# A change to a kernel

A Trainium2 kernel in raw Bass. Each change is traced through the code before it is run; then its result is given, and at the end why.

## The inputs

The reference program's inputs, by name, type and shape:

~~~text
x: float32 [64, 64, 128]
ctx_1024: float32 [64, 64, 128]
mask_BxS2_fk1: float32 [64, 64]
mask_BxS2_ik0: int32 [64, 64]
L0_xattn_Wq: float32 [128, 1024]
L0_xattn_Wk: float32 [128, 1024]
L0_xattn_Wv: float32 [128, 1024]
L0_xattn_Wo: float32 [1024, 128]
L0_ffn_rW1: float32 [128, 512]
L0_ffn_rb1: float32 [512]
L0_ffn_rW2: float32 [512, 512]
L0_ffn_rb2: float32 [512]
L0_ffn_rW3: float32 [512, 8]
L0_ffn_rb3: float32 [8]
L0_ffn_eW1: float32 [8, 128, 512]
L0_ffn_eb1: float32 [8, 512]
L0_ffn_eW2: float32 [8, 512, 128]
L0_ffn_eb2: float32 [8, 128]
L1_xattn_q_w: float32 [128, 128]
L1_xattn_q_b: float32 [128]
L1_xattn_k_w: float32 [128, 128]
L1_xattn_k_b: float32 [128]
L1_xattn_v_w: float32 [128, 128]
L1_xattn_v_b: float32 [128]
L1_ffn_kernel: bfloat16 [128, 128]
L1_ffn_input_scale: float32 [1]
L1_ffn_kernel_scale: float32 [1]
L1_ffn_bias: bfloat16 [128]
L2_xattn_Wq: float32 [128, 128]
L2_xattn_bq: float32 [128]
L2_xattn_Wk: float32 [128, 128]
L2_xattn_bk: float32 [128]
L2_xattn_Wv: float32 [128, 128]
L2_xattn_bv: float32 [128]
L2_xattn_Wo: float32 [128, 128]
L2_xattn_bo: float32 [128]
L2_ffn_router_w: float32 [8, 128]
L2_ffn_w1: float32 [8, 512, 128]
L2_ffn_b1: float32 [8, 512]
L2_ffn_w2: float32 [8, 128, 512]
L2_ffn_b2: float32 [8, 128]
L3_xattn_q_w: float32 [128, 128]
L3_xattn_q_b: float32 [128]
L3_xattn_k_w: float32 [128, 128]
L3_xattn_k_b: float32 [128]
L3_xattn_v_w: float32 [128, 128]
L3_xattn_v_b: float32 [128]
L3_xattn_o_w: float32 [128, 128]
L3_xattn_o_b: float32 [128]
L3_ffn_router_w: float32 [8, 128]
L3_ffn_experts_bias: float32 [8]
L3_ffn_w1: float32 [8, 128, 256]
L3_ffn_w3: float32 [8, 128, 256]
L3_ffn_w2: float32 [8, 256, 128]
L3_ffn_sw1: float32 [1, 128, 256]
L3_ffn_sw3: float32 [1, 128, 256]
L3_ffn_sw2: float32 [1, 256, 128]
~~~

## The kernel

This version passes the check below. Parts that the changes do not touch are left out, as marked.

~~~python
import itertools
from contextlib import ExitStack
import numpy as np
import concourse.bass as bass
from concourse import mybir
F32 = mybir.dt.float32
F32R = mybir.dt.float32r
BF16 = mybir.dt.bfloat16
U32 = mybir.dt.uint32
I32 = mybir.dt.int32
ALU = mybir.AluOpType
ACT = mybir.ActivationFunctionType
# ... lines 13 to 30 left out
GROUPS = {
# ... lines 32 to 54 left out
    "route": [("route_lower", [P, P], BF16), ("route_ones", [P, P], BF16),
# ... lines 56 to 93 left out
        self.banks = stack.enter_context(nc.psum_tensor("banks", [P, 8 * 512], F32))
        self.bank = [self.banks[:, 512 * n:512 * n + 512] for n in range(8)]
# ... lines 96 to 157 left out
    for _ in range(NEWTON_STEPS):
# ... lines 159 to 171 left out
    for _ in itertools.islice(links, count):
# ... lines 173 to 175 left out
def normalize(core, u, out, rstd, sem, k=1, c=0):
# ... lines 177 to 182 left out
def allocate(core, names, stack=None):
    for group in names:
        core.groups[group] = GROUPS[group]
        core.loaded[group] = core.sem("loaded_" + group)
        core.loads[group] = DMA_INC * len(GROUPS[group])
# ... lines 188 to 191 left out
        for name, _, _ in GROUPS[group]:
# ... lines 193 to 195 left out
        for name, shape, _ in GROUPS[group]:
# ... lines 197 to 220 left out
def wide_attention(core, later):
# ... lines 222 to 225 left out
    with ExitStack() as stack:
# ... lines 227 to 252 left out
        v_made, v_taken = sem("v_made"), sem("v_taken")
# ... lines 254 to 258 left out
        s_bank, p_bank, t_bank, o_bank = core.bank[0:2], core.bank[2:4], core.bank[4:6], core.bank[6:8]
# ... lines 260 to 268 left out
        with nc.Block() as block:
# ... lines 270 to 329 left out
            def _(dve):
# ... lines 331 to 348 left out
                def between(step, place):
# ... lines 350 to 374 left out
                    if 18 <= step < 22 and place == 3:
                        part = slice(8 * (step - 18), 8 * (step - 17))
                        nc.vector.tensor_scalar(w["minus_huge"][:, part], w["mask_i_rows"][:, part], 0.0, MASKED, ALU.is_gt, ALU.mult)
# ... lines 378 to 381 left out
                def body(s):
# ... lines 383 to 418 left out
                    if p.inside(TILES):
                        for n in range(2):
                            dve.wait_ge(k_made, p.at(2, 1 + n))
                            at = 4 * (p.off % 2) + 2 * n
                            nc.vector.tensor_copy(k_t[p.off // 2 % 2][:, at:at + 2].rearrange("p f t -> p (f t)"), p_bank[n][:]
# ... lines 424 to 428 left out
            def _(act):
# ... lines 430 to 434 left out
                def body(s):
# ... lines 436 to 454 left out
                    if e.inside(TILES):
# ... lines 456 to 460 left out
                        for n in range(2):
                            act.wait_ge(v_made, e.at(2, 1 + n))
                            nc.scalar.copy(v[:, n].rearrange("p f d -> p (f d)"), p_bank[n][:]).then_inc(v_taken, 1)
                    if p.inside(TILES):
                        for n in range(2):
                            act.wait_ge(q_made, p.at(2, 1 + n))
                            at = 4 * (p.off % 2) + 2 * n
                            nc.scalar.copy(q_t[p.off // 2 % 2][:, at:at + 2].rearrange("p f t -> p (f t)"), p_bank[n][:]
# ... lines 469 to 484 left out
            def _(pe):
# ... lines 486 to 495 left out
                def body(s):
# ... lines 497 to 511 left out
                    if e.inside(TILES):
# ... lines 513 to 520 left out
                            for g in range(4):
                                ins = nc.tensor.transpose(t_bank[n][:, g * P:(g + 1) * P],
                                                          probs[e.parity][:, 4 * n + g].rearrange("p h k -> p (h k)"), w["ident"][:])
                            ins.then_inc(pt_made, 1)
                        for n in range(2):
                            if p.inside(TILES):
                                pe.wait_ge(k_taken, p.at(2, -1 + n))
                            elif n == 0:
                                pe.wait_ge(k_taken, 2 * TILES)
                                pe.wait_ge(v_taken, e.at(2, 0))
                            for row in range(2):
                                h2 = row ^ n
                                ins = nc.tensor.matmul(p_bank[n][half(row), :], ctx_m[e.off // 2 % slots][:, e.off % 2, half(n)],
                                                       w["wide_wv"][:, h2 * 512:(h2 + 1) * 512], start=True, stop=True)
                            ins.then_inc(v_made, 1)
                    if p.inside(TILES):
                        q = halved_step(p if p.off % 2 == 0 else p.minus(1))
                        pe.wait_ge(high_taken, q.at(1, 1))
                        pe.wait_ge(low_taken, q.at(1, 1))
                        for n in range(2):
                            if e.inside(TILES):
                                pe.wait_ge(v_taken, e.at(2, 1 + n))
                            elif p.past(1):
                                pe.wait_ge(k_taken, p.at(2, -1 + n))
                            at = 4 * (p.off % 2) + 2 * n
                            if p.off == 0 and n == 0:
                                pe.wait_ge(split_low, 1)
                            project(p_bank[n], (at, at + 1), wq_high, wq_low, x_high, x_low, q_made)
                    if d.inside(TILES):
                        arrived(core, pe, "wide_later")
                        pe.wait_ge(ht_taken, d.at(2, 2))
                        for g in range(PAIRS):
                            ins = nc.tensor.matmul(o_bank[0][:, 0:P], heads_t[:, g], w["wide_wo"][:, g], start=(g == 0),
                                                   stop=(g == PAIRS - 1))
                        ins.then_inc(made_y, 1)
                    if p.inside(TILES):
                        pe.wait_ge(ctx_high_ready, q.at(1, 1))
                        pe.wait_ge(ctx_low_ready, q.at(1, 1))
                        for n in range(2):
                            pe.wait_ge(q_taken, p.at(2, 1 + n))
                            at = 4 * (p.off % 2) + 2 * n
                            if p.off == 0 and n == 0:
                                pe.wait_ge(split_low, 2)
                            project(p_bank[n], (at, at + 1), wk_high, wk_low, ctx_high, ctx_low, k_made)
                    if e.inside(TILES):
                        pe.wait_ge(pt_taken, e.at(2, 2))
                        pe.wait_ge(v_taken, e.at(2, 2))
                        if d.inside(TILES):
                            pe.wait_ge(added, d.at(1, 1))
                        pe.sem_inc(settled, 1)
                        for f in range(PAIRS):
                            for h2 in range(2):
                                for n in range(2):
                                    rows = half(h2 ^ n)
                                    ins = nc.tensor.matmul(o_bank[n][half(h2), f * SEQ:(f + 1) * SEQ], v[rows, n, f],
                                                           probs_t[rows, f, half(n)], start=True, stop=True)
                        ins.then_inc(headed, 1)
                    if s.off % 2 == 0 and s.inside(TILES):
                        q = halved_step(s)
                        pe.wait_ge(xhat_ready, q.at(1, 1))
                        if e.inside(TILES):
                            pe.wait_ge(pt_taken, e.at(2, 1))
                        elif q.past(1):
                            pe.wait_ge(low_taken, q.at(1, 0))
                        for t in range(2):
                            ins = nc.tensor.transpose(t_bank[0][:, t * P:(t + 1) * P], xhat[:, t], w["ident"][:])
                        ins.then_inc(xt_made, 1)
                pipelined(pe, TILES, LAG, body, 8)
def keep_warm(core, bank, n):
# ... lines 590 to 595 stand in the diff
    span = slice(at, at + 2) if isinstance(at, int) else bass.ds(at, 2)
    return buffer[:, span, :]
def narrow_attention(core, name, over_keys, masked_keys, later=(), early=True):
    nc, w, args = core.nc, core.w, core.args
    hd = D // HEADS
    scale = hd ** -0.5
    projects = name != "attn1"
    flat = "p t c -> p (t c)"
    LAG = 4 if over_keys else 5
    def stages(s):
        return s.minus(LAG), s.minus(4), s.minus(3), s.minus(2), s.minus(1)
    with ExitStack() as stack:
        sb = lambda n, shape, dt=F32: core.sb(f"{name}_{n}", shape, dt, stack)
        sem = lambda n: core.stage_sem(f"{name}_{n}")
        ctx = [sb(f"ctx{n}", [P, 2, P]) for n in range(4)]
        shift = sb("shift", [P, TILES])
        xhat = [sb(f"xhat{n}", [P, 2, P]) for n in range(2)]
        x_t = sb("x_t", [P, 2 * P])
        row_t = [sb(f"row_t{n}", [P, 2, P]) for n in range(2)]
        col_t = [sb(f"col_t{n}", [P, 2 * P]) for n in range(2)]
        col_bd = sb("col_bd", [P, 4, 2 * P])
        top = sb("top", [P, 4, 8])
        probs = [sb(f"probs{n}", [P, 2, HEADS, SEQ]) for n in range(2)]
        inverse = sb("inverse", [P, 2 * HEADS])
        based = [sb(f"based{n}", [P, 2, P]) for n in range(2)]
        constant = sb("constant", [P, P])
        if over_keys:
            prepare_parts = [sb(f"prepare{n}", [P, P]) for n in range(3)]
            prepare_link = sem("prepare_link")
        if masked_keys:
            mask_stage = [sb(f"mask_stage{n}", [P, 2, SEQ], BF16) for n in range(2)]
        if over_keys:
            probs_t = [sb(f"probs_t{n}", [P, PAIRS, P]) for n in range(2)]
            v_bd = [sb(f"v_bd{n}", [P, 2, 2, PAIRS, 2, hd + 1]) for n in range(2)]
            heads = sb("heads", [P, 2, P])
            heads_t = sb("heads_t", [P, 2, P])
        else:
            halves = sb("halves", [P, 2, HEADS, SEQ // 2])
            total = sb("total", [P, 2 * HEADS])
            v_biased = [sb(f"v_biased{n}", [P, 2, P]) for n in range(2)]
            v_bd = [sb(f"v_bd{n}", [P, 2, PAIRS, 2, 2, hd]) for n in range(2)]
            heads_t = sb("heads_t", [P, 2, 2, P])
            rows_w = sb("rows_w", [P, 2, 2, 2, P])
        ctx_landed = [sem(f"ctx_landed{n}") for n in range(4)]
        zeroed, weighted, const_made, const_ready = sem("zeroed"), sem("weighted"), sem("const_made"), sem("const_ready")
        norm_ready = sem("norm_ready")
        xhat_ready, xt_made, xt_taken = sem("xhat_ready"), sem("xt_made"), sem("xt_taken")
        projected, qk_taken, spread = sem("projected"), sem("qk_taken"), sem("spread")
        mask_staged = sem("mask_staged")
        scored, topped, shifted, exped = sem("scored"), sem("topped"), sem("shifted"), sem("exped")
        v_made, v_taken = sem("v_made"), sem("v_taken")
        pt_made, pt_taken, headed = sem("pt_made"), sem("pt_taken"), sem("headed")
        halved, summed, inverted, scaled, normed = sem("halved"), sem("summed"), sem("inverted"), sem("scaled"), sem("normed")
        ht_made, ht_taken, made_y = sem("ht_made"), sem("ht_taken"), sem("made_y")
        based_ready, added, duo_stats_made = sem("based_ready"), sem("added"), sem("duo_stats_made")
        s_bank = core.bank[0:4]
        pt_bank = core.bank[4:6]
        p_bank = core.bank[6]
        h_bank = core.bank[7] if over_keys else core.bank[4]
        y_bank = core.bank[7]
        y_of = lambda t: y_bank[:, 256 + t * P:256 + (t + 1) * P]
        row_w, col_w = (name + "_wq", name + "_wk") if over_keys else (name + "_wk", name + "_wq")
        row_b, col_b = (name + "_bq", name + "_bk") if over_keys else (name + "_bk", name + "_bq")
        with nc.Block() as block:
            @block.sync
            def _(sp):
                def body(s):
                    if s.inside(DUOS):
                        slot = s.off % 4
# ... lines 665 to 677 left out
            def _(pool):
# ... lines 679 to 699 left out
                def spread_columns(u):
                    if masked_keys:
                        if u.past(2):
                            pool.wait_ge(scored, u.at(1, -1))
                        nc.gpsimd.tensor_copy(mask_stage[u.parity][:], duo_of(w["minus_huge"], u)).then_inc(mask_staged, 1)
# ... lines 705 to 751 left out
            def _(dve):
# ... lines 753 to 818 left out
                def bias_values(b):
# ... lines 820 to 822 left out
                    nc.vector.tensor_tensor(
                        v_biased[b.parity][:], p_bank[:, 0:256].rearrange("p (t c) -> p t c", t=2),
                        w[name + "_bv"][:].unsqueeze(1).to_broadcast([P, 2, P]), ALU.add).then_inc(v_taken, 1)
# ... lines 826 to 870 left out
            def _(act):
                arrived(core, act, name)
                act.wait_ge(norm_ready, 1)
                def body(s):
# ... lines 875 to 880 left out
                    if p.inside(DUOS):
                        act.wait_ge(xt_made, p.at(1, 1))
                        nc.scalar.copy(x_t[:], p_bank[:, 0:256]).then_inc(xt_taken, 1)
# ... lines 884 to 888 left out
                    def take_probs(t):
                        for n in range(2):
# ... lines 891 to 893 left out
                            nc.scalar.copy(probs_t[t][:, 4 * n:4 * n + 4].rearrange("p f q -> p (f q)"), pt_bank[n][:]
# ... lines 895 to 897 left out
                    if p.inside(DUOS):
# ... lines 899 to 901 left out
                        nc.scalar.activation(col_t[p.parity][:], p_bank[:, 256:512], ACT.Identity, bias=w[col_b][:, 0:1]
                                             ).then_inc(qk_taken, 1)
                        nc.scalar.activation(row_t[p.parity][:].rearrange(flat), p_bank[:, 0:256], ACT.Identity,
# ... lines 905 to 916 left out
                    if b.inside(DUOS):
                        if over_keys:
# ... lines 919 to 923 left out
                            for h2 in range(2):
                                rows = slice(SEQ * h2, SEQ * h2 + SEQ)
                                ins = nc.scalar.copy(
                                    v_bd[b.parity][rows, :, :, :, h2, 0:hd].rearrange("p t b f d -> p (t b f) d"),
                                    p_bank[rows, 0:256].rearrange("p (n d) -> p n d", d=hd))
                            ins.then_inc(v_taken, 1)
# ... lines 930 to 935 left out
            def _(pe):
# ... lines 937 to 940 left out
                keep_warm(core, s_bank[3], 10)
# ... lines 942 to 970 left out
                def x_back(u):
                    pe.wait_ge(xhat_ready, u.at(1, 1))
                    if u.past(2):
                        pe.wait_ge(v_taken, u.at(1, -1))
                    if u.past(1):
                        pe.wait_ge(qk_taken, u.at(2, 0))
                    for t in range(2):
                        ins = nc.tensor.transpose(p_bank[:, t * P:(t + 1) * P], xhat[u.parity][:, t], w["ident"][:])
                    ins.then_inc(xt_made, 1)
                def probs_back(u, t):
                    pe.wait_ge(exped, u.at(2, 1 + t))
                    for n in range(2):
# ... lines 983 to 986 left out
                        for g in range(4):
                            f = 4 * n + g
                            ins = nc.tensor.transpose(pt_bank[n][:, g * P:g * P + P],
# ... lines 990 to 1008 left out
                def project(u):
# ... lines 1010 to 1013 left out
                    nc.tensor.matmul(p_bank[:, 256:512], w[col_w][:], cols, start=True, stop=True)
                    nc.tensor.matmul(p_bank[:, 0:256], w[row_w][:], rows, start=True, stop=True).then_inc(projected, 1)
                def values(u):
# ... lines 1017 to 1019 left out
                    elif u.past(1):
                        pe.wait_ge(v_taken, u.at(1, 0))
                    context = ctx[u.off % 4]
                    for t in range(2):
                        if not over_keys:
                            ins = nc.tensor.matmul(p_bank[:, t * P:(t + 1) * P], context[:, t], w[name + "_wv"][:],
                                                   start=True, stop=True)
                            continue
                        for b in range(2):
                            for h2 in range(2):
                                at = (2 * t + b) * SEQ
                                ins = nc.tensor.matmul(p_bank[half(h2), at:at + SEQ], context[:, t, half(b)],
                                                       w[name + "_wv"][:, half(h2)], start=True, stop=True)
                    ins.then_inc(v_made, 1)
                def attend(u, t):
                    if t == 0:
                        pe.wait_ge(v_taken, u.at(1, 1))
# ... lines 1037 to 1064 left out
                def body(s):
# ... lines 1066 to 1082 left out
                    if s.i is None and s.off == 1:
                        keep_warm(core, s_bank[3], 4)
# ... lines 1085 to 1089 left out
                    if s.i is None and s.off == 2:
                        keep_warm(core, core.bank[5], 4)
                    if b.inside(DUOS) and not over_keys:
                        keep_warm(core, core.bank[5], 3)
# ... lines 1094 to 1144 left out
def fp8_product(core):
    nc, w = core.nc, core.w
    with ExitStack() as stack:
# ... lines 1148 to 1165 left out
        with nc.Block() as block:
# ... lines 1167 to 1281 left out
            def _(pe):
# ... lines 1283 to 1297 left out
                keep_warm(core, core.bank[4], 12)
# ... lines 1299 to 1312 left out
def sparse_experts(core, name, out=None):
# ... lines 1314 to 1325 left out
    with ExitStack() as stack:
# ... lines 1327 to 1339 left out
        before = sb("before", [P, 2, (TILES + 1) * EXPERTS], BF16)
# ... lines 1341 to 1399 left out
        with nc.Block() as block:
# ... lines 1401 to 1653 left out
            def _(pe):
# ... lines 1655 to 1679 left out
                keep_warm(core, core.bank[0], 6)
# ... lines 1681 to 1689 left out
                nc.tensor.matmul(rank_bank[:, at], w["route_lower"][:], chosen[:], start=False, stop=True)
# ... lines 1691 to 1694 left out
                for q in range(UNITS):
# ... lines 1696 to 1703 left out
                    keep_warm(core, core.bank[0], 10 if q == UNITS - 1 else 3)
# ... lines 1705 to 1711 left out
                        nc.tensor.transpose(turn_bank[b % 2][:, 0:P], x_rows[b % GATHERS][:], w["ident"][:]).then_inc(turned, 1)
                    if items(n - TO_HIDDEN):
                        m = n - TO_HIDDEN
                        pe.wait_ge(turn_taken, m + 1)
                        pe.wait_ge(staged_w, m + 1)
                        if m >= DEEP:
                            pe.wait_ge(hid_ready, m - DEEP + 1)
                        for f in range(nf):
                            ins = nc.tensor.matmul(hid_bank[m % DEEP][:, f * P:(f + 1) * P], staged[m % STAGED][:, f * P:(f + 1) * P],
                                                   xb_t[m % DEEP][:], start=True, stop=True)
                        ins.then_inc(hid_made, 1)
                    if items(n - TO_OUTPUT):
                        m = n - TO_OUTPUT
                        pe.wait_ge(hid_ready, m + 1)
                        if m >= 2:
                            pe.wait_ge(y_taken, m - 1)
                        for f in range(nf):
                            at = w2_at + f * P
                            ins = nc.tensor.matmul(y_bank[m % 2][:, 0:P], hidden[m % DEEP][:, f], staged[m % STAGED][:, at:at + P],
                                                   start=(f == 0), stop=(f == nf - 1))
                        ins.then_inc(y_made, 1)
ROW = P + 4
QUAD = 4
QUADS = TILES // QUAD
SLOT_SPACE = EXPERTS * TOKENS + BLOCKS * P
CLEARS = 8
class Dispatch:
    def __init__(self, core, stack):
        sb = lambda n, shape, dt=F32: core.sb("moe3_" + n, shape, dt, stack)
        self.xhat = sb("xhat", [P, TILES, ROW])
        self.x_t = sb("x_t", [P, UNITS, UTOK])
        self.logits = [sb(f"logits{n}", [P, QUAD, EXPERTS]) for n in range(2)]
        self.match = sb("match", [P, QUAD, EXPERTS])
        self.best = sb("best", [P, 2, QUAD])
        self.first = sb("first", [P, QUAD])
        self.one_hot = [sb(f"one_hot{n}", [P, 2, QUAD, EXPERTS]) for n in range(2)]
        self.chosen = [sb(f"chosen{n}", [P, QUAD, EXPERTS], BF16) for n in range(2)]
        self.tally = sb("tally", [P, EXPERTS])
        self.seen = [sb(f"seen{n}", [P, EXPERTS], BF16) for n in range(2)]
        self.ranks = sb("ranks", [P, QUAD, EXPERTS])
        self.placed = sb("placed", [P, 2, QUAD, EXPERTS])
        self.pos = sb("pos", [P, 2, QUAD])
        self.slot = sb("slot", [P, 2, TILES], U32)
        self.apart = sb("apart", [P, TILES])
        self.shift = sb("dispatch_shift", [P, TILES])
        self.slotted = core.sem("moe3_slotted")
        self.sent = [core.sem(f"moe3_sent{n}") for n in range(QUAD)]
        self.bumped = core.sem("moe3_bumped")
    def send(self, core, pool, g, k, after):
        nc = core.nc
        tiles = slice(QUAD * g, QUAD * g + QUAD)
        pool.wait_ge(self.slotted, g + 1)
        if k == 1:
            for t in range(QUAD):
                pool.wait_ge(self.sent[t], after * DMA_INC)
            nc.gpsimd.tensor_copy(self.xhat[:, tiles, P].bitcast(U32), core.w["route_dest"][:, 1, tiles]).then_inc(self.bumped, 1)
            pool.wait_ge(self.bumped, g + 2)
        for t in range(QUAD):
            at = QUAD * g + t
            nc.gpsimd.indirect_dma_start(
                core.rows, bass.IndirectOffsetOnAxis(ap=self.slot[:, k, at:at + 1], axis=0), self.xhat[:, at], None
            ).then_inc(self.sent[t], DMA_INC)
SHARED_FIRST = 26
TAKEN_EARLY = 15
LOADS = 16
def attention_into_experts(core, d, out):
    nc, w, args = core.nc, core.w, core.args
    name = "attn3"
    hd = D // HEADS
# ... lines 1781 to 1786 stand in the diff
    w2_at = 2 * hid_cols
    first_e = 1
    results = nc.dram_tensor("moe3_results", (2 * TOKENS + SLOT_SPACE, D), F32).ap()
    by_token = lambda ap: ap.rearrange("(p t) c -> p t c", p=P)
    with ExitStack() as stack:
        sb = lambda n, shape, dt=F32: core.sb(f"{name}_{n}", shape, dt, stack)
        sem = lambda n: core.stage_sem(f"{name}_{n}")
        until_back = core.sb("moe3_until_back", [P, 2 * TILES * P], F32, stack)
        y_in = until_back[:].rearrange("p (k t c) -> p k t c", k=2, c=P)
        ctx = [sb(f"ctx{n}", [P, 2, P]) for n in range(4)]
        shift = sb("shift", [P, TILES])
        xhat = [sb(f"xhat{n}", [P, 2, P]) for n in range(2)]
        x_t = sb("x_t", [P, 2 * P])
        row_t = [sb(f"row_t{n}", [P, 2, P]) for n in range(2)]
        col_bd = [until_back[:, 6144 + 1024 * n:7168 + 1024 * n].rearrange("p (g c) -> p g c", g=4) for n in range(2)]
        group_bias = sb("group_bias", [P, 4])
        top = sb("top", [P, 4, 8])
        probs = [until_back[:, 2048 * n:2048 * n + 2048].rearrange("p (t h k) -> p t h k", t=2, k=SEQ) for n in range(2)]
        inverse = sb("inverse", [P, 2 * HEADS])
        based = [sb(f"based{n}", [P, 2, P]) for n in range(2)]
        constant = sb("constant", [P, P])
        probs_t = [until_back[:, 4096 + 1024 * n:5120 + 1024 * n].rearrange("p (f q) -> p f q", q=P) for n in range(2)]
        v_bd = [sb(f"v_bd{n}", [P, 2, 2, PAIRS, 2, hd + 1]) for n in range(2)]
        heads = sb("heads", [P, 2, P])
        heads_t = sb("heads_t", [P, 2, P])
        ctx_landed = [sem(f"ctx_landed{n}") for n in range(4)]
        zeroed, const_made, const_ready, norm_ready = (sem(n) for n in ("zeroed", "const_made", "const_ready", "norm_ready"))
        xhat_ready, xt_made, xt_taken = sem("xhat_ready"), sem("xt_made"), sem("xt_taken")
        projected, qk_taken, biased = sem("projected"), sem("qk_taken"), sem("biased")
        scored, topped, shifted, exped = sem("scored"), sem("topped"), sem("shifted"), sem("exped")
        v_made, v_taken = sem("v_made"), sem("v_taken")
        pt_made, pt_taken, headed = sem("pt_made"), sem("pt_taken"), sem("headed")
        inverted, normed = sem("inverted"), sem("normed")
        ht_made, ht_taken, made_y = sem("ht_made"), sem("ht_taken"), sem("made_y")
        based_ready, added, duo_stats_made = sem("based_ready"), sem("added"), sem("duo_stats_made")
        scale_link, pick_link, filled = sem("scale_link"), sem("pick_link"), sem("filled")
        quad_normed, row_ready, rt_made, rt_taken = sem("quad_normed"), sem("row_ready"), sem("rt_made"), sem("rt_taken")
        logits_made, logits_taken = sem("logits_made"), sem("logits_taken")
        chosen_made, ranked, rank_taken, seen_made = sem("chosen_made"), sem("ranked"), sem("rank_taken"), sem("seen_made")
        s_bank, pt_bank, p_bank, h_bank = core.bank[0:4], core.bank[4:6], core.bank[6], core.bank[7]
        y_of = lambda t: h_bank[:, 256 + t * P:256 + (t + 1) * P]
        row_of = lambda v: v.rearrange("p (t e) -> p t e", e=EXPERTS)
        LOGITS_AT, RANKS_AT = 288, 320
        small_bank = lambda late: pt_bank[0] if late else h_bank
        rank_of = lambda late: row_of(small_bank(late)[:, RANKS_AT:RANKS_AT + QUAD * EXPERTS])
        inside = lambda u: 0 <= u < DUOS
        pair = lambda buffer, u: buffer[:, 2 * u:2 * u + 2]
        moe = lambda n, shape, dt=F32: core.sb(f"moe3_{n}", shape, dt, stack)
        signal = lambda n: core.stage_sem(f"moe3_{n}")
        counts_u = moe("counts_u", [P, EXPERTS], U32)
        blocks_of, left = moe("blocks_of", [P, EXPERTS]), moe("left", [P, EXPERTS])
        sums = moe("sums", [P, EXPERTS, EXPERTS])
        ends, passed, skipped = moe("ends", [P, EXPERTS]), moe("passed", [P, EXPERTS]), moe("skipped", [P, EXPERTS])
        place_of = moe("place_of", [P, 2])
        known_at = moe("known_at", [1, 2, P], I32)
        lean, weight = moe("lean", [P, TILES]), moe("weight", [P, 2, TILES])
        staged = [moe(f"staged{n}", [P, cols]) for n in range(STAGED)]
        x_rows = [moe(f"x_rows{n}", [P, ROW]) for n in range(LOADS)]
        xb_t = [moe(f"xb_t{n}", [P, P]) for n in range(DEEP)]
        hidden = [moe(f"hidden{n}", [P, nf, P]) for n in range(DEEP)]
        gate = [moe(f"gate{n}", [P, nf, P]) for n in range(DEEP)]
        y_rows = [moe(f"y_rows{n}", [P, P]) for n in range(GATHERS)]
        route, counted, spelled = signal("route"), signal("counted"), signal("spelled")
        known, leaned, weighted = signal("known"), signal("leaned"), signal("weighted")
        landed = [signal(f"landed{n}") for n in range(LOADS)]
        scattered = [signal(f"scattered{n}") for n in range(GATHERS)]
        turned, turn_taken, staged_w = signal("turned"), signal("turn_taken"), signal("staged_w")
        hid_made, gate_ready, hid_ready = signal("hid_made"), signal("gate_ready"), signal("hid_ready")
        y_made, y_taken = signal("y_made"), signal("y_taken")
# ... lines 1856 to 1864 left out
        with nc.Block() as block:
# ... lines 1866 to 1932 left out
            def _(dve):
# ... lines 1934 to 2174 left out
                take_logits(12, 4, 24, pt_bank[0])
# ... lines 2176 to 2184 left out
                take_logits(13, 4, 28, pt_bank[1])
# ... lines 2186 to 2245 left out
            def _(act):
# ... lines 2247 to 2254 left out
                def take_rows(n, first, count):
                    act.wait_ge(rt_made, n + 1)
                    at = first % 2 * 2 * P
                    nc.scalar.copy(d.x_t[:, first // 2, at:at + 2 * P * count], pt_bank[1][:, 0:2 * P * count]).then_inc(rt_taken, 1)
# ... lines 2259 to 2270 left out
                for s in range(STEPS_ALL):
# ... lines 2272 to 2277 left out
                    if inside(p):
                        act.wait_ge(xt_made, p + 1)
                        nc.scalar.copy(x_t[:], p_bank[:, 0:256]).then_inc(xt_taken, 1)
                    def take_probs(t):
                        for n in range(2):
# ... lines 2283 to 2285 left out
                            nc.scalar.copy(probs_t[t][:, 4 * n:4 * n + 4].rearrange("p f q -> p (f q)"), pt_bank[n][:]
# ... lines 2287 to 2289 left out
                    if inside(p):
# ... lines 2291 to 2295 left out
                        for g in range(4):
                            ins = nc.scalar.activation(col_bd[p % 2][:, g], p_bank[:, 256:512], ACT.Identity, bias=group_bias[:, g:g + 1],
                                                       scale=w["group_mask"][:, g:g + 1])
                        ins.then_inc(qk_taken, 1)
                        nc.scalar.activation(row_t[p % 2][:].rearrange(flat), p_bank[:, 0:256], ACT.Identity, bias=w["attn3_bq"][:, 0:1]
# ... lines 2301 to 2311 left out
                    if inside(b):
# ... lines 2313 to 2317 left out
                        for h2 in range(2):
                            rows = slice(SEQ * h2, SEQ * h2 + SEQ)
                            ins = nc.scalar.copy(v_bd[b % 2][rows, :, :, :, h2, 0:hd].rearrange("p t b f d -> p (t b f) d"),
                                                 p_bank[rows, 0:256].rearrange("p (n d) -> p n d", d=hd))
                        ins.then_inc(v_taken, 1)
# ... lines 2323 to 2354 left out
                    if n == SHARED_FIRST - 4:
                        act.wait_ge(known, 1)
                        for b in range(2):
                            stage(b)
                    if item(n + 1) and item(n + 1)[0] and item(n + 1)[1] >= 2:
                        stage(item(n + 1)[1])
                nc.scalar.activation(lean[:], d.apart[:], ACT.Tanh, scale=0.5).then_inc(leaned, 1)
                act.wait_ge(weighted, 1)
                for u in range(UNITS):
                    act.wait_ge(y_landed[u], 2 * DMA_INC)
                    for t in range(UNIT):
                        at = u * UNIT + t
                        ins = nc.scalar.activation(y_in[:, 1, at], y_in[:, 1, at], ACT.Copy, scale=weight[:, 1, at:at + 1])
                    ins.then_inc(rows_scaled, 1)
            @block.tensor
            def _(pe):
                arrived(core, pe, "ident", name, "moe3", "route")
                nc.tensor.matmul(y_of(0), w["attn3_bv"][:], w["attn3_wo"][:], start=True, stop=True).then_inc(const_made, 1)
                keep_warm(core, s_bank[3], 10)
                pe.wait_ge(const_ready, 1)
                half = lambda b: slice(SEQ * b, SEQ * b + SEQ)
                def scores(u):
                    pe.wait_ge(qk_taken, 2 * u + 2)
                    if u >= 1:
                        pe.wait_ge(shifted, u)
                    for t in range(2):
                        for b in range(2):
                            for j in range(4):
                                r, at = slice(32 * j, 32 * j + 32), t * P + SEQ * b
                                ins = nc.tensor.matmul(s_bank[j][half(b), t * 256:t * 256 + 256], row_t[u % 2][r, t, half(b)],
                                                       col_bd[u % 2][r, :, at:at + SEQ], start=True, stop=True)
                    ins.then_inc(scored, 1)
                def heads_back(u):
                    pe.wait_ge(normed, u + 1)
                    for t in range(2):
                        ins = nc.tensor.transpose(h_bank[:, t * P:(t + 1) * P], heads[:, t], w["ident"][:])
                    ins.then_inc(ht_made, 1)
                def x_back(u):
                    pe.wait_ge(xhat_ready, u + 1)
                    if u >= 2:
                        pe.wait_ge(v_taken, u - 1)
                    if u >= 1:
                        pe.wait_ge(qk_taken, 2 * u)
                    for t in range(2):
                        ins = nc.tensor.transpose(p_bank[:, t * P:(t + 1) * P], xhat[u % 2][:, t], w["ident"][:])
                    ins.then_inc(xt_made, 1)
                def probs_back(u, t):
                    pe.wait_ge(exped, 2 * u + 1 + t)
                    for n in range(2):
                        if t == 1:
                            pe.wait_ge(pt_taken, 4 * u + 1 + n)
                        elif u >= 1:
                            pe.wait_ge(pt_taken, 4 * u - 1 + n)
                        for g in range(4):
                            f = 4 * n + g
                            ins = nc.tensor.transpose(pt_bank[n][:, g * P:g * P + P],
                                                      probs[u % 2][:, t, 2 * f:2 * f + 2].rearrange("p h k -> p (h k)"), w["ident"][:])
                        ins.then_inc(pt_made, 1)
                def outputs(u):
                    pe.wait_ge(ht_taken, u + 1)
                    for t in range(2):
                        ins = nc.tensor.matmul(y_of(t), heads_t[:, t], w["attn3_wo"][:], start=True, stop=True)
                    ins.then_inc(made_y, 1)
                def project(u):
                    pe.wait_ge(xt_taken, u + 1)
                    pe.wait_ge(ctx_landed[u % 4], (u // 4 + 1) * DMA_INC)
                    nc.tensor.matmul(p_bank[:, 256:512], w["attn3_wk"][:], ctx[u % 4][:].rearrange(flat), start=True, stop=True)
                    nc.tensor.matmul(p_bank[:, 0:256], w["attn3_wq"][:], x_t[:], start=True, stop=True).then_inc(projected, 1)
                def values(u):
                    pe.wait_ge(qk_taken, min(2 * u + 4, 2 * DUOS))
                    if u == DUOS - 1:
                        pe.wait_ge(v_taken, u)
                    for t in range(2):
                        for b in range(2):
                            for h2 in range(2):
                                at = (2 * t + b) * SEQ
                                ins = nc.tensor.matmul(p_bank[half(h2), at:at + SEQ], ctx[u % 4][:, t, half(b)],
                                                       w["attn3_wv"][:, half(h2)], start=True, stop=True)
                    ins.then_inc(v_made, 1)
                def attend(u, t):
                    if t == 0:
                        pe.wait_ge(v_taken, u + 1)
                        if u >= 1:
                            pe.wait_ge(added, u)
                    for n in range(2):
                        pe.wait_ge(pt_taken, 4 * u + 2 * t + n + 1)
                        for g in range(4):
                            f = 4 * n + g
                            for b in range(2):
                                at = (t * PAIRS + f) * 2 * (hd + 1)
                                ins = nc.tensor.matmul(h_bank[half(b), at:at + 2 * (hd + 1)], probs_t[t][:, f, half(b)],
                                                       v_bd[u % 2][:, t, b, f].rearrange("p h d -> p (h d)"), start=True, stop=True)
                    ins.then_inc(headed, 1)
                def rows_back(u, at):
                    pe.wait_ge(row_ready, u + 1)
                    for t in range(2):
                        ins = nc.tensor.transpose(pt_bank[1][:, at + t * P:at + t * P + P], d.xhat[:, 2 * u + t, 0:P], w["ident"][:])
                    return ins
                def make_logits(n, first, count, bank):
                    pe.wait_ge(rt_taken, n + 1)
                    for t in range(2 * count):
                        at, to = first % 2 * 2 * P + t * P, LOGITS_AT + t * EXPERTS
                        ins = nc.tensor.matmul(bank[:, to:to + EXPERTS], d.x_t[:, first // 2, at:at + P],
                                               w["moe3_rw"][:, 0:EXPERTS], start=True, stop=True)
                    ins.then_inc(logits_made, 1)
                def rank(g, late):
                    pe.wait_ge(chosen_made, g + 1)
                    pe.wait_ge(seen_made, g + 1)
                    chosen, seen, out = d.chosen[g % 2], d.seen[g % 2], rank_of(late)
                    nc.tensor.matmul(out, w["route_lower"][:], chosen[:], start=True, stop=False)
                    for t in range(1, QUAD):
                        nc.tensor.matmul(out[:, t:QUAD], w["route_ones"][:], chosen[:, 0:QUAD - t], start=False, stop=False)
                    nc.tensor.matmul(out, w["route_ones"][:], seen[:].unsqueeze(1).to_broadcast([P, QUAD, EXPERTS]),
                                     start=False, stop=True).then_inc(ranked, 1)
                def to_hidden(m):
                    routed, b = item(m)
                    if routed:
                        pe.wait_ge(turn_taken, b + 1)
                        pe.wait_ge(staged_w, b + 1)
                        weights, rhs = staged[b % STAGED][:], xb_t[b % DEEP][:]
                    else:
                        weights, rhs = w["moe3_pack"][:, 0], d.x_t[:, b // UNIT, b % UNIT * P:(b % UNIT + 1) * P]
                    if m >= DEEP:
                        pe.wait_ge(hid_ready, m - DEEP + 1)
                    for k in range(2 * nf):
                        ins = nc.tensor.matmul(hid_bank[m % DEEP][:, k * P:(k + 1) * P], weights[:, k * P:(k + 1) * P], rhs,
                                               start=True, stop=True)
                    ins.then_inc(hid_made, 1)
                def to_output(m):
                    routed, b = item(m)
                    weights = staged[b % STAGED][:] if routed else w["moe3_pack"][:, 0]
                    pe.wait_ge(hid_ready, m + 1)
                    if m >= 2:
                        pe.wait_ge(y_taken, m - 1)
                    for f in range(nf):
                        at = w2_at + f * P
                        ins = nc.tensor.matmul(y_bank[m % 2][:, 0:P], hidden[m % DEEP][:, f], weights[:, at:at + P],
                                               start=(f == 0), stop=(f == nf - 1))
                    ins.then_inc(y_made, 1)
                def spell():
                    pe.wait_ge(route, 9)
                    for k in range(2):
                        ins = nc.tensor.matmul(spell_bank[0:1, k * P:(k + 1) * P], place_of[:, k:k + 1], w["ident"][:], start=True, stop=True)
                    ins.then_inc(spelled, 1)
                for s in range(STEPS_ALL):
                    f, c, b, p = s - 4, s - 3, s - 2, s - 1
                    if inside(b):
                        scores(b)
                    if inside(f):
                        heads_back(f)
                    if inside(p):
                        x_back(p)
# ... lines 2507 to 2512 stand in the diff
                    if s == 1:
                        keep_warm(core, s_bank[3], 4)
                    if inside(c):
                        attend(c, 0)
# ... lines 2517 to 2522 stand in the diff
                        attend(c, 1)
                    if 0 <= s - 7 < 12:
# ... lines 2525 to 2532 stand in the diff
                    if s == STEPS_ALL - 2:
                        pe.wait_ge(shifted, DUOS)
                        for m in range(4):
                            to_hidden(m)
                make_logits(12, 12, 2, pt_bank[0])
                pe.wait_ge(v_taken, DUOS)
                pe.wait_ge(added, DUOS)
                pe.wait_ge(logits_taken, 12)
                pe.wait_ge(rank_taken, 5)
                for m in range(2):
# ... lines 2543 to 2548 stand in the diff
                    to_output(m)
                    to_hidden(m + 4)
                make_logits(13, 14, 2, pt_bank[1])
                for m in range(4, 6):
                    to_output(m)
                    to_hidden(m + 4)
                pe.wait_ge(logits_taken, 14)
                pe.wait_ge(rank_taken, 6)
                rank(6, True)
                for m in range(6, 8):
                    to_output(m)
# ... lines 2560 to 2565 stand in the diff
                pe.wait_ge(rank_taken, QUADS)
                pe.wait_ge(seen_made, QUADS + 1)
                nc.tensor.matmul(count_bank[:, 0:EXPERTS], w["route_ones"][:], d.seen[QUADS % 2][:], start=True, stop=True).then_inc(counted, 1)
                for n in range(TAKEN_EARLY, len(order) + TO_OUTPUT):
                    if item(n) and item(n)[0]:
                        b = item(n)[1]
                        pe.wait_ge(landed[b % LOADS], (b // LOADS + 1) * DMA_INC)
                        if b >= 2:
                            pe.wait_ge(turn_taken, b - 1)
                        else:
                            pe.wait_ge(known, 1)
                        nc.tensor.transpose(turn_bank[b % 2][:, 0:P], x_rows[b % LOADS][:, 0:P], w["ident"][:]).then_inc(turned, 1)
                    if item(n - TO_HIDDEN):
                        to_hidden(n - TO_HIDDEN)
                    if n == TAKEN_EARLY + 1:
                        spell()
                    if item(n - TO_OUTPUT):
                        to_output(n - TO_OUTPUT)
class RingUses:
    def __init__(self, ring):
        self.ring, self.at = ring, {}
        for s in range(STEPS):
            if s - 5 in range(UNITS):
                self.add("weights", s - 5, 2)
            self.add_slot(s, 0)
            if s < UNITS:
                self.add("router1", s, 4)
            self.add_slot(s, 1)
            if s - 5 in range(UNITS):
                self.add("output", s - 5, 2)
            if s < UNITS:
                self.add("router2", s, 2)
            self.add_slot(s, 2)
            if s < UNITS:
                self.add("router2", s, 2, 2)
            if s - 1 in range(UNITS):
                self.add("dispatch", s - 1, 2)
            self.add_slot(s, 3)
            if s - 5 in range(UNITS):
                self.add("final", s - 5, 1)
    def add_slot(self, s, k):
        if slot_of(s, k) in range(SLOT_COUNT):
            self.add("hidden", slot_of(s, k), 2)
    def add(self, name, key, count, first=0):
        for k in range(first, first + count):
            self.at[name, key, k] = len(self.at)
    def bank(self, name, key, k):
        return self.at[name, key, k] % self.ring
    def before(self, name, key, k):
        return self.at[name, key, k] // self.ring
    def past(self, name, key, k):
        return self.at[name, key, k] // self.ring + 1
SLOTS = 2 * CAPACITY
GROUP = 2
GCOLS = GROUP * UNIT * SLOTS
GROUPED = UNITS // GROUP
SLOT_COUNT = GROUPED * EXPERTS
STEPS = UNITS + 5
KEPT_SEL = 6
def slot_of(s, k):
    return 4 * (s - 3) + k
def capacity_experts(core):
    nc, w = core.nc, core.w
    nf = 4
    half_e = EXPERTS // 2
    half = half_e * SLOTS
    ucols = UNIT * SLOTS
    with ExitStack() as stack:
        sb = lambda n, shape, dt=F32: core.sb(f"moe0_{n}", shape, dt, stack)
# ... lines 2635 to 2974 left out
                        nc.tensor.matmul(small[:, 0:UNIT * EXPERTS], w["earlier"][:], chosen[:].rearrange("p t e -> p (t e)"),
                                         start=True, stop=True).then_inc(placed, 1)
# ... lines 2977 to 3016 left out
def program(nc, args, out):
    with ExitStack() as stack:
        core = Core(nc, stack, args)
        small = ["const", "attn1", "moe_const", "route", "dispatch", "fp8", "attn2", "attn3"]
        allocate(core, ["ident"] + small)
        core.rows, core.cleared = nc.dram_tensor("moe3_rows", (SLOT_SPACE, ROW), F32).ap(), core.sem("moe3_cleared")
        core.w["minus_huge"] = core.sb("minus_huge", [P, TILES, SEQ], BF16)
# ... lines 3024 to 3045 left out
def kernel(**inputs):
# ... lines 3047 to 3087 left out
    earlier = (token[:, None] // SEQ == token[None, :] // SEQ) & (token[:, None] < token[None, :])
# ... lines 3089 to 3117 left out
    laid["route_lower"] = (np.arange(P)[:, None] < np.arange(P)[None, :]).astype(bf16)
# ... lines 3119 to 3144 left out
~~~

## The check

Each version is built for the chip and then run in the instruction-level simulator with its race detector on. The run must end, and the outputs must be finite and agree with the reference within bounds. A version can fail by a data race, a semaphore race, a deadlock, NaN or inf, wrong values, a read of memory that it has not written, or a refusal by the build. The simulator fills memory that was never written with NaN and refuses most reads of bytes that still belong to an earlier tile.

## Change 1, to the kernel above

~~~diff
--- before.py
+++ after.py
@@ -590,6 +590,10 @@
     moving = core.w["minus_huge"][:, 0:8].rearrange("p t k -> p (t k)")
     for _ in range(n):
         core.nc.tensor.matmul(bank[:], core.w["route_lower"][:], moving, start=True, stop=True)
+def keep_warm_half(core, bank, n):
+    moving = core.w["minus_huge"][:, 0:4].rearrange("p t k -> p (t k)")
+    for _ in range(n):
+        core.nc.tensor.matmul(bank[:, 256:512], core.w["route_lower"][:], moving, start=True, stop=True)
 DUOS = TILES // 2
 def duo_of(buffer, u):
     at = u.at(2, 0)
@@ -1781,6 +1785,7 @@
     scale = hd ** -0.5
     flat = "p t c -> p (t c)"
     STEPS_ALL = DUOS + 4
+    ROUTED_FROM = 6
     nf = 2
     hid_cols = nf * P
     cols = w["moe3_pack"].shape[2]
@@ -2507,6 +2512,8 @@
                     if inside(c):
                         probs_back(c, 0)
                     if inside(f):
+                        if s > DUOS:
+                            keep_warm_half(core, p_bank, 12)
                         outputs(f)
                     if inside(p):
                         project(p)
@@ -2517,6 +2524,8 @@
                         probs_back(c, 1)
                     if inside(b):
                         values(b)
+                        if s >= ROUTED_FROM:
+                            keep_warm_half(core, p_bank, 4)
                     if s == 2:
                         keep_warm(core, core.bank[5], 4)
                     if inside(c):
@@ -2525,8 +2534,9 @@
                         make_logits(s - 7, s - 7, 1, h_bank)
                     if s >= 9 and s % 2 == 1 and s < 19:
                         rank((s - 9) // 2, False)
-                    if 0 <= s - 6 < 12:
-                        rows_back(s - 6, 0).then_inc(rt_made, 1)
+                    if 0 <= s - ROUTED_FROM < 12:
+                        keep_warm(core, pt_bank[0], 2)
+                        rows_back(s - ROUTED_FROM, 0).then_inc(rt_made, 1)
                     if s == 18:
                         rows_back(12, 0)
                         rows_back(13, 256).then_inc(rt_made, 1)
@@ -2543,6 +2553,7 @@
                     to_output(m)
                     to_hidden(m + 4)
                 rank(5, True)
+                keep_warm_half(core, p_bank, 16)
                 rows_back(14, 0)
                 rows_back(15, 256).then_inc(rt_made, 1)
                 for m in range(2, 4):
@@ -2560,6 +2571,7 @@
                     to_hidden(m + 4)
                 pe.wait_ge(rank_taken, 7)
                 rank(7, True)
+                keep_warm_half(core, p_bank, 16)
                 to_output(8)
                 to_hidden(12)
                 to_output(9)
~~~

### Trace

1. The diff, hunk by hunk.
- Hunk 1 adds `keep_warm_half(core, bank, n)`: n matmuls into `bank[:, 256:512]`, reading `route_lower` and `minus_huge[:, 0:4]`.
- Hunk 2 adds the constant `ROUTED_FROM = 6`.
- Hunk 3 puts 12 half matmuls into `p_bank` (bank 6) before `outputs(f)` when `s > DUOS`.
- Hunk 4 puts 4 half matmuls into `p_bank` after `values(b)` when `s >= 6`.
- Hunk 5 renames 6 to `ROUTED_FROM` and puts two full-bank matmuls into `pt_bank[0]` (bank 4) before `rows_back`.
- Hunks 6 and 7 put 16 half matmuls into `p_bank` after `rank(5, True)` and after `rank(7, True)`.
No semaphore, wait or SBUF buffer changes.

2. Operands of the new helper. `minus_huge` is `[P, TILES, SEQ]` BF16, and `SLOT`-independent arithmetic suffices: the tail handles duos up to 15, so DUOS is 16, TILES 32 and STEPS_ALL 20. The old helper flattens 8 tiles into a 512-column bank, so SEQ is 64 and 4 tiles give 256 columns, which equals the output width. The stationary operand is `[P, P]` BF16. The output is fp32 in PSUM, within one bank. Both operands are SBUF, legal for TensorE. `arrived(core, pe, "ident", name, "moe3", "route")` covers `route_lower`. The same function already reads `minus_huge[:, 0:8]` at `keep_warm(core, s_bank[3], 10)`, before any new call, and the new slice is a subset of that one. No later write of it is printed. The operands hold up.

3. Hunk 4 and the keys half of bank 6. Question: can the four matmuls overwrite `p_bank[:, 256:512]` before ScalarE finishes the projected columns? Its reader is the four-pass `nc.scalar.activation(col_bd[p % 2][:, g], p_bank[:, 256:512], ...)`, closed by `ins.then_inc(qk_taken, 1)`, with a second activation on `p_bank[:, 0:256]` for the row side.
- s = 6: b = 4, p = 5. `project(5)` has been issued in this step. `values(4)` waits `qk_taken >= min(12, 32) = 12`, which is two counts for each of duos 0 to 5. Duo 5's columns are therefore read.
- s = 10: b = 8, p = 9. The wait is 20, covering duos 0 to 9.
- s = 16: b = 14, p = 15. The wait is 32, covering all 16 duos.
- s = 17: b = 15. The wait is min(34, 32) = 32, with no new projection.
The new matmuls sit behind that wait on the PE queue. The next useful writer of those columns is `project(p)` one step later, also PE, with `start=True`. The Trainium skill's TensorE page states that matmuls start and complete in program order, so the dummy product cannot land on top of a later projection. This closes.

4. Hunk 4 and the values half of the same bank. After `ins.then_inc(v_made, 1)`, ScalarE may begin copying `p_bank[rows, 0:256]` into `v_bd`. The four dummies write columns 256 to 511, so no byte is shared. But the accesses share a bank, and nothing orders them: ScalarE's `v_taken` is not awaited before the dummies. The skill's PSUM page says that on silicon a TensorE write and a ScalarE read of one bank × quadrant collide even at disjoint columns. Whether this check counts disjoint columns of a bank as a conflict has to be weighed.

5. Evidence on that point from printed code that passes. In steps 7 to 18, `attend(c, 1)` increments `headed` after writing `h_bank` columns up to (1·8+7)·18 + 18 = 288. The next PE work, `make_logits(s - 7, s - 7, 1, h_bank)`, writes columns 288 onward and waits only `rt_taken >= s - 6`. That count comes from a ScalarE copy of rows transposed one step earlier. No PE wait there covers the consumer of the heads in `h_bank`; the next one is `pe.wait_ge(normed, u + 1)` in a later step. The layout, with LOGITS_AT exactly 288, relies on disjoint columns. The consumer's own lines are left out, so this is strong evidence rather than proof that the detector works by bytes.

6. Written bits. Each dummy has `start=True`, which clears the bits over the whole of bank 6. Is an accumulation group open there? Projections, transposes and values each use single start/stop matmuls. The data in columns 0 to 255 is not erased: the skill says that clearing removes bits, not data. ScalarE can still read its values. No partial sum is lost.

7. Hunk 3. It runs for s = 17, 18, 19, with f = 13, 14, 15. The last projection was at s = 16, and `values(14)` in that same step waited `qk_taken >= 32`. Every reader of `p_bank[:, 256:512]` is finished before s = 17. `outputs(f)` uses `h_bank`, a different bank, and retains `ht_taken`. The 12 dummies contain no wait and feed none, so they add no cycle.

8. Hunk 5. `keep_warm(core, pt_bank[0], 2)` writes all 512 columns of bank 4 for s = 6 to 17. Question: is ScalarE still copying probabilities? c runs from 3 to 14, always inside. Directly before, `attend(c, 1)` waits `pt_taken >= 4c + 3` for n = 0 and `4c + 4` for n = 1. At s = 6 that is 15 and 16; at s = 17 it is 59 and 60. `probs_back(c, 1)` made the last contents, and those counts mean that both banks were taken. `attend` itself reads SBUF `probs_t`. `rows_back` writes bank 5 and is untouched. Bank 4 receives late logits or ranks only after the loop, by `make_logits(12, 12, 2, pt_bank[0])`. Next step's `probs_back(c, 0)` overwrites bank 4 from the same engine. This closes by `attend`'s waits.

9. Hunks 6 and 7. The definitions of `y_bank`, `turn_bank`, `spell_bank` and `count_bank` are left out. The waits `v_taken >= DUOS` and `added >= DUOS` before the first `to_output` suggest that the two output banks are 6 and 7. The printed use is `y_bank[m % 2][:, 0:P]`, disjoint from 256 to 511. Each `to_output` finishes its two-term group before returning, so no group is open when the bits are cleared. `rank(5, True)` and `rank(7, True)` accumulate in bank 4 and end with `stop=True` first. Turn, spell and count writes come later on PE than both bursts, so those results cannot be overwritten by them. Hidden outputs `to_hidden(0)` to `(3)` were gated by `shifted >= DUOS`, which points to the score banks; bank 6 is not among them. Nothing printed reads bank 6's upper half in this tail.

10. Weighing. No count changes, so deadlock and semaphore races have no new source; operands were already in use; dummy contents are never consumed. The riskiest access is the dummy write to `p_bank[:, 256:512]` during the value copy from `[:, 0:256]`. Byte overlap is closed by `pe.wait_ge(qk_taken, min(2 * u + 4, 2 * DUOS))`. The remaining risk is a bank-granular detector, against which step 5 weighs. The forecast is that it passes, with a bank conflict as the alternative.

Verdict before the run: it passes the check (chance of passing: 77 in 100).

### Result

The version failed with a data race.

~~~text
PsumBankConflict: PSUM bank conflict (core 0): Activation READ(banks) and the earlier PE WRITE(banks) both use PSUM bank 6, partitions 0-31, and nothing orders them: the earlier instruction is PE instruction #8232 and engine Activation is only synchronized with PE instructions through #8228.
Prior Instruction I-25800 :  PE Matmult out=[dt.float32@banks_set+3328:[[4096, 128], [1, 256]]] in=[dt.bfloat16@minus_huge_set:[[2048, 128], [1, 256]], dt.bfloat16@route_lower_sb_set:[[128, 128], [1, 128]]] start_tensor_calc=True stop_tensor_calc=True tile_size=(128, 128) tile_position=(0, 0) 
Current Instruction I-23170 : ACT TensorCopy wait:S[attn3_headed]>=6 out=[dt.float32@attn3_v_bd0_set:[[576, 64], [18, 32], [1, 8]]] in=[dt.float32@banks_set+3072:[[4096, 64], [1, 256]]] 
~~~

## Trying a fix

Step 4 found this. PE #8228 ends `values(4)`; #8232 is the fourth dummy at banks+3328. ScalarE's copy from +3072, waiting `headed` >= 6, shares bank 6. Dummies belong before `values`' matmuls; steps 7 and 9 also reason by columns.

~~~diff
--- before.py
+++ after.py
@@ -2430,4 +2430,6 @@
                     if u == DUOS - 1:
                         pe.wait_ge(v_taken, u)
+                    if u + 2 >= ROUTED_FROM:
+                        keep_warm_half(core, p_bank, 4)
                     for t in range(2):
                         for b in range(2):
@@ -2514,4 +2516,5 @@
                     if inside(f):
                         if s > DUOS:
+                            pe.wait_ge(v_taken, min(s - 2, DUOS))
                             keep_warm_half(core, p_bank, 12)
                         outputs(f)
@@ -2525,6 +2528,4 @@
                     if inside(b):
                         values(b)
-                        if s >= ROUTED_FROM:
-                            keep_warm_half(core, p_bank, 4)
                     if s == 2:
                         keep_warm(core, core.bank[5], 4)
@@ -2554,5 +2555,5 @@
                     to_hidden(m + 4)
                 rank(5, True)
-                keep_warm_half(core, p_bank, 16)
+                keep_warm_half(core, pt_bank[1], 16)
                 rows_back(14, 0)
                 rows_back(15, 256).then_inc(rt_made, 1)
@@ -2572,5 +2573,5 @@
                 pe.wait_ge(rank_taken, 7)
                 rank(7, True)
-                keep_warm_half(core, p_bank, 16)
+                keep_warm_half(core, pt_bank[1], 16)
                 to_output(8)
                 to_hidden(12)
~~~

In `values`, the `qk_taken` and `v_taken` waits, with `x_back`'s earlier one, leave bank 6 idle, and `v_made` follows the dummies. The wait before the 12 continues `x_back`'s count, s - 2: 15, 16, 16, so a deadlock is unlikely. Bank 6 likely holds outputs later, so both bursts of 16 use bank 5: the first where `rows_back` writes anyway, the second after `rank_taken` >= 7. Left-out bank assignments are the remaining risk. Chance of passing: 87 in 100.

The patched version passed the check.

The run confirms that the patched version passes this check; it was not run on a chip. The patch cures the reported pair. The four dummies no longer overlap the value copy, the drain bursts wait for `v_taken`, and both bursts of 16 leave bank 6. Moving those two rests on a guess at the left-out `y_bank`. No run tested the `v_taken` wait or the two moves alone, so their need is not proven.

## Why change 1 failed

The rule that decides the case is in the message: both accesses "use PSUM bank 6, partitions 0-31", so disjoint columns do not separate them. Before the change, PE's next write to bank 6 after `values(b)` was `x_back(b + 2)`, behind `pe.wait_ge(v_taken, u - 1)`, which counts the copy of duo b, for b up to 13; for b = 14 it was `values(15)`, behind its own `pe.wait_ge(v_taken, u)`; in the tail `pe.wait_ge(v_taken, DUOS)` stood before the outputs.

A chip would be exposed too (not run): the PSUM page reports `PSUM_COLLISION` for a TensorE write against a ScalarE read of one bank × quadrant even at disjoint columns, with wrong data likely in the reads.

The trace in hindsight. Step 4 found the exact pair, and cited the right rule; step 5 then set it aside. It said that the `h_bank` layout "relies on disjoint columns", because no PE wait before `make_logits` covers the consumer of the heads. The order can also run the other way: that consumer is not printed, and it may itself wait for `logits_made` and read after the logits are written, so the passing code proved nothing about the detector. With `v_made` issued before the dummies and no `v_taken` wait, step 4 already had enough to forecast a failure.

Step 7 too reasoned by columns only. Step 9 also reasoned by columns only, although it guessed that bank 6 is an output bank. The counts in steps 3, 5 and 8 recount correctly.

To carry over. When filler matmuls are added to a PSUM bank, order them against every ScalarE or VectorE access to the same bank and quadrant, disjoint columns included; a matmul issued after the one that signals the reader is not covered by that signal.
